# A change to a kernel

A Trainium2 kernel in raw Bass. Each change is traced through the code before it is run; then its result is given, and at the end why.

## The inputs

The reference program's inputs, by name, type and shape:

~~~text
L0_attn_hidden_states: float32 [8, 512, 128]
L0_attn_Wq: float32 [128, 256]
L0_attn_Wk: float32 [128, 256]
L0_attn_Wv: float32 [128, 128]
L0_attn_Wo: float32 [128, 128]
L0_ffn_Wg: float32 [128, 512]
L0_ffn_bg: float32 [512]
L0_ffn_Wu: float32 [128, 512]
L0_ffn_bu: float32 [512]
L0_ffn_Wd: float32 [512, 128]
L0_ffn_bd: float32 [128]
L0_ffn_Wq: float32 [128, 512]
L0_ffn_keys: float32 [4, 64, 2, 64]
L0_ffn_down_embed: float32 [512, 128]
L0_ffn_up_embed: float32 [512, 128]
L1_attn_norm1_w: float32 [128]
L1_attn_norm2_w: float32 [128]
L1_attn_in_proj_w: float32 [128, 512]
L1_attn_in_proj_b: float32 [512]
L1_attn_conv_w: float32 [256, 1, 3]
L1_attn_conv_b: float32 [256]
L1_attn_dt_w: float32 [256, 64]
L1_attn_dt_b: float32 [64]
L1_attn_bp_w: float32 [256, 64]
L1_attn_bp_b: float32 [64]
L1_attn_cp_w: float32 [256, 64]
L1_attn_cp_b: float32 [64]
L1_attn_s2i_w: float32 [64, 256]
L1_attn_s2i_b: float32 [256]
L1_attn_D_param: float32 [256]
L1_attn_out_w: float32 [256, 128]
L1_attn_out_b: float32 [128]
L1_attn_gate_w: float32 [128, 4]
L1_attn_gate_b: float32 [4]
L1_attn_e_w1: float32 [4, 128, 512]
L1_attn_e_b1: float32 [4, 512]
L1_attn_e_w2: float32 [4, 512, 128]
L1_attn_e_b2: float32 [4, 128]
L1_ffn_Wqkv: float32 [6, 128, 3072]
L1_ffn_q_scale: float32 [6, 64]
L1_ffn_k_scale: float32 [6, 64]
L1_ffn_Wo: float32 [6, 1024, 128]
L1_ffn_ln_g: float32 [6, 128]
L1_ffn_ln_b: float32 [6, 128]
L1_ffn_W1: float32 [6, 128, 682]
L1_ffn_b1: float32 [6, 682]
L1_ffn_W2: float32 [6, 341, 128]
L1_ffn_b2: float32 [6, 128]
~~~

## The kernel

This version passes the check below. Parts that the changes do not touch are left out, as marked.

~~~python
from contextlib import ExitStack
import numpy as np
import concourse.bass as bass
from concourse import mybir
from concourse.alu_op_type import AluOpType as ALU
ACT = mybir.ActivationFunctionType
F32 = mybir.dt.float32
BF16 = mybir.dt.bfloat16
AX = mybir.AxisListType
P = 128
SEQS, SEQ = 8, 512
TILE = 128
TILES = SEQ // TILE
DEPTH = 6
HEADS, DH = 16, 64
HALF = DH // 2
LOOK = 32
BAND = LOOK + TILE
FF = 341
FCH = [(0, 128), (128, 128), (256, FF - 256)]
QK_SCALE = 8.0
NORM_MIN = 1e-12
LN_SHIFT = 20
W_QK = 0
W_V = W_QK + 2 * HEADS * DH
W_O = W_V + HEADS * DH
W_1 = W_O + HEADS * DH
W_2 = W_1 + 2 * FF
W_P = W_2 + 3 * P
PAR = {"qA": 0, "qB": 1, "kA": 2, "kB": 3, "g": 4, "b": 5, "b1": 6, "b2": 12}
W_END = W_P + 13
class Signal:
    def __init__(self, sem, per=0):
        self.sem, self.per, self.n = sem, per, 0
    def up(self, ins):
        ins.then_inc(self.sem, 1)
        self.n += 1
    def wait(self, eng, n, turn=0):
        eng.wait_ge(self.sem, turn * self.per + n if self.per else n)
    def wait_own(self, eng, turn=0):
        self.wait(eng, self.n, turn)
    def full(self):
        assert self.n == self.per, (self.n, self.per)
def network(nc, xf, w_dram, tab_dram, const, depth, seqs):
    with ExitStack() as ctx:
        def sb(name, shape, dt=F32):
            return ctx.enter_context(nc.sbuf_tensor("c_" + name, shape, dt))
        def ps(name, shape, dt=F32):
            return ctx.enter_context(nc.psum_tensor("c_" + name, shape, dt))
        def sig(name, per=0):
            return Signal(ctx.enter_context(nc.semaphore("c_" + name)), per)
        ident, ones_mean, ones_head, col = const.ident, const.mean, const.head, const.col
        W = sb("W", [P, W_END])
        base = sb("base", [P, 4, SEQ])
        TC = sb("TC", [P, 2, 2, SEQ])
        TS = sb("TS", [P, 2, 2, SEQ])
        xs = sb("xs", [P, SEQ])
        ab = sb("ab", [P, 2, 2, SEQ])
        sq = sb("sq", [P, 2, SEQ])
        lnr = sb("lnr", [P, SEQ])
# ... lines 61 to 64 left out
        QK = sb("QK", [P, 2, 4, 2, SEQ])
        V = sb("V", [P, TILES, HEADS * DH])
        OT = sb("OT", [P, HEADS // 2, SEQ])
        mx = sb("mx", [P, 2, 4])
        nb = sb("nb", [P, 2, 4])
        sums = sb("sums", [P, 2, 4])
# ... lines 71 to 82 left out
        S = ps("S", [P, 4, 512])
        PAB = ps("PAB", [P, 2, 512])
        PT = ps("PT", [P, 512])
        PX = ps("PX", [P, 512])
        def wqk(kind, g, half):
            c = W_QK + ((kind * 4 + g) * 2 + half) * P
            return W[:, c:c + P]
        def par(name, k=0):
            return W[:, W_P + PAR[name] + k:W_P + PAR[name] + k + 1]
        NS = 16
        weights_in = sig("weights_in")
        base_in = sig("base_in")
        layer_done = sig("layer_done", 1)
        tables = sig("tables", 8)
        zeroed = sig("zeroed")
        shifted = sig("shifted", 2)
        projected = sig("projected", 8)
        copied = sig("copied", 8)
        summed = sig("summed", 8)
        logs = sig("logs", 8)
        rinvs = sig("rinvs", 8)
        prods = sig("prods", 16)
# ... lines 105 to 138 left out
        with nc.Block() as block:
            @block.sync
            def _(sp):
                sp.dma_start(base[:, :, :], tab_dram).then_inc(base_in.sem, 16)
                with sp.Fori(0, depth) as l:
                    layer_done.wait(sp, 0, l * seqs)
                    sp.dma_start(W[:, :], w_dram[bass.ds(l, 1), :, :].rearrange("a p c -> (a p) c")).then_inc(weights_in.sem, 16)
            @block.gpsimd
            def _(pool):
                zeroed.up(nc.gpsimd.memset(Pb[:, :, :, 0:128], 0.0))
                zeroed.up(nc.gpsimd.memset(x1[:, 0:1], 0.0))
                def rotate(u, turn):
                    prods.wait(pool, 2 * u + 2, turn)
                    if u >= 2:
                        qk_ready.wait(pool, u - 1, turn)
                    r = rot[:, u % 2]
                    rotated.up(nc.gpsimd.tensor_tensor(r[:, 0, :], tc_[:, 0, :], ts_[:, 1, :], ALU.subtract))
                    rotated.up(nc.gpsimd.tensor_tensor(r[:, 1, :], tc_[:, 1, :], ts_[:, 0, :], ALU.add))
                def normalise(n, turn):
                    rs_ready.wait(pool, n + 1, turn)
                    lo = 96 if n % 4 else 128
                    p = Pb[:, n % 2, :, lo:]
                    r = rs[:, n % 2, :].unsqueeze(2).broadcast_to([P, 4, 96 + BAND - lo])
                    p_ready.up(nc.gpsimd.tensor_tensor(p, p, r, ALU.mult))
                with pool.Fori(0, depth) as l:
                    with pool.Fori(0, seqs) as s:
                        turn = l * seqs + s
                        for q in (rotated, p_ready):
                            q.n = 0
                        rotate(0, turn)
                        rotate(1, turn)
                        for n in range(NS):
                            normalise(n, turn)
                            if n // 4 < 3 and n % 4 == 1:
                                rotate(2 * (n // 4) + 2, turn)
                            if n // 4 < 3 and n % 4 == 3:
                                rotate(2 * (n // 4) + 3, turn)
                        rotated.full()
                        p_ready.full()
            @block.scalar
            def _(act):
                nc.scalar.preload_act_table_set("natural_log_exp_and_others")
                def halves(u, turn):
                    projected.wait(act, u + 1, turn)
                    if u >= 2:
                        prods.wait(act, 2 * u - 2, turn)
                    if u >= 1:
                        summed.wait(act, u, turn)
                    nc.scalar.activation(ab[:, u % 2], PAB[:, :, :], ACT.Copy)
                    copied.up(nc.scalar.activation(sq[:, :, :], PAB[:, :, :], ACT.Square))
                def inverse_norm(u, turn):
                    summed.wait(act, u + 1, turn)
                    if u >= 2:
                        qk_ready.wait(act, u - 1, turn)
                    if u >= 1:
                        rinvs.wait(act, u, turn)
                    logs.up(nc.scalar.activation(lnr[:, :], PAB[:, 0, :], ACT.Ln, bias=col["tiny"], scale=float(2 ** LN_SHIFT)))
                    logs.wait(act, u + 1, turn)
                    rinvs.up(nc.scalar.activation(rinv[:, u % 2], lnr[:, :], ACT.Exp, bias=col["shift"], scale=-0.5))
                def v_copy(i, turn):
                    v_done.wait(act, i + 1, turn)
                    src = (PT, PX)[i % 2]
                    v_copied.up(nc.scalar.activation(V[:, i // 2, (i % 2) * 512:(i % 2) * 512 + 512], src[:, :], ACT.Copy))
                def exp(n, turn):
                    nb_ready.wait(act, n + 1, turn)
                    if n >= 2:
                        pt_done.wait(act, n - 1, turn)
                        rs_ready.wait(act, n - 1, turn)
                    lo = 0 if n % 4 else LOOK
                    for j in range(4):
                        e = nc.scalar.activation(Pb[:, n % 2, j, 96 + lo:], S[:, j, lo:BAND], ACT.Exp,
                                                 bias=nb[:, n % 2, j:j + 1], scale=QK_SCALE, accum_out=sums[:, n % 2, j:j + 1])
                    exps.up(e)
                def prev_copy(n, turn):
                    if n % 4:
                        pt_done.wait(act, n + 1, turn)
                        if n >= 2:
                            pv_done.wait(act, n - 1, turn)
                        px_copied.up(nc.scalar.activation(PT2s[:, n % 2], PX[:, 256:384].rearrange("p (j q) -> p j q", j=4), ACT.Copy))
                def out_copy(n, turn):
                    g, t = n // 4, n % 4
                    pv_done.wait(act, n + 1, turn)
                    po_copied.up(nc.scalar.activation(OT[:, 2 * g:2 * g + 2, t * TILE:(t + 1) * TILE],
                                                      PX[:, 0:256].rearrange("p (j q) -> p j q", j=2), ACT.Copy))
                zeroed.wait(act, 2)
                with act.Fori(0, depth) as l:
                    with act.Fori(0, seqs) as s:
                        turn = l * seqs + s
                        act.wait_ge(weights_in.sem, l * 16 + 16)
                        mine = (copied, logs, rinvs, v_copied, exps, px_copied, po_copied, squared, lnv, rstd_ready, gelus)
                        for q in mine:
# ... lines 230 to 266 left out
            def _(pe):
                def proj(u, turn):
                    kind, g = unit[u]
                    if u == 0:
                        shifted.wait(pe, 2, turn)
                    else:
                        copied.wait(pe, u, turn)
                        logs.wait(pe, u, turn)
                    nc.tensor.matmul(PAB[:, 0, :], wqk(kind, g, 0), xs[:, :], start=True, stop=True)
                    projected.up(nc.tensor.matmul(PAB[:, 1, :], wqk(kind, g, 1), xs[:, :], start=True, stop=True))
                def sumsq(u, turn):
                    copied.wait(pe, u + 1, turn)
                    nc.tensor.matmul(PAB[:, 0, :], ones_head, sq[:, 0, :], start=True, stop=False)
                    summed.up(nc.tensor.matmul(PAB[:, 0, :], ones_head, sq[:, 1, :], start=False, stop=True))
                def v_proj(i, turn):
                    if i >= 2:
                        v_copied.wait(pe, i - 1, turn)
                    t, h = i // 2, i % 2
                    v_done.up(nc.tensor.matmul((PT, PX)[h][:, :], xs[:, t * TILE:(t + 1) * TILE],
                                               W[:, W_V + h * 512:W_V + h * 512 + 512], start=True, stop=True))
                def scores(n, turn):
# ... lines 288 to 290 left out
                    if n >= 1:
                        exps.wait(pe, n, turn)
                    lo = 0 if t else LOOK
                    k0 = t * TILE - LOOK + lo
                    for j in range(4):
# ... lines 296 to 302 left out
                def turn_probs(n, turn):
                    p_ready.wait(pe, n + 1, turn)
                    if n >= 1:
                        pt_copied.wait(pe, n, turn)
                        po_copied.wait(pe, n, turn)
                    else:
                        v_copied.wait(pe, 8, turn)
                    for j in range(4):
# ... lines 311 to 331 left out
                with pe.Fori(0, depth) as l:
                    with pe.Fori(0, seqs) as s:
                        turn = l * seqs + s
                        pe.wait_ge(weights_in.sem, l * 16 + 16)
                        mine = (projected, summed, v_done, s_done, pt_done, pv_done, wo_done, mean_done, var_done, hg_done, w2_done)
                        for q in mine:
# ... lines 338 to 383 left out
            def _(dve):
                def products(u, turn):
                    kind = unit[u][0]
                    copied.wait(dve, u + 1, turn)
                    if u >= 1:
                        rotated.wait(dve, 2 * u, turn)
                    prods.up(nc.vector.tensor_tensor(tc_[:, :, :], ab[:, u % 2], TC[:, kind], ALU.mult))
                    prods.up(nc.vector.tensor_tensor(ts_[:, :, :], ab[:, u % 2], TS[:, kind], ALU.mult))
                def finish(u, turn):
                    kind, g = unit[u]
                    rotated.wait(dve, 2 * u + 2, turn)
                    rinvs.wait(dve, u + 1, turn)
                    r = rinv[:, u % 2].unsqueeze(1).broadcast_to([P, 2, SEQ])
                    qk_ready.up(nc.vector.scalar_tensor_tensor(out=QK[:, kind, g], in0=r, scalar=1.0 / NORM_MIN,
                                                               in1=rot[:, u % 2], op0=ALU.min, op1=ALU.mult))
                def row_max(n, turn):
                    s_done.wait(dve, n + 1, turn)
                    lo = 0 if n % 4 else LOOK
                    maxed.up(nc.vector.tensor_reduce(mx[:, n % 2], S[:, :, lo:BAND], AX.X, ALU.max))
                    maxed.wait(dve, n + 1, turn)
                    if n >= 2:
                        exps.wait(dve, n - 1, turn)
                    nb_ready.up(nc.vector.tensor_scalar(nb[:, n % 2], mx[:, n % 2], -QK_SCALE, None, ALU.mult))
                def inv_sum(n, turn):
                    exps.wait(dve, n + 1, turn)
                    if n >= 2:
                        p_ready.wait(dve, n - 1, turn)
                    rs_ready.up(nc.vector.reciprocal(rs[:, n % 2], sums[:, n % 2]))
                def pt_copy(n, turn):
                    pt_done.wait(dve, n + 1, turn)
                    if n >= 2:
                        pv_done.wait(dve, n - 1, turn)
                    pt_copied.up(nc.vector.tensor_copy(PTs[:, n % 2], PT[:, :].rearrange("p (j q) -> p j q", j=4)))
                dve.wait_ge(base_in.sem, 16)
                zeroed.wait(dve, 2)
                with dve.Fori(0, depth) as l:
                    dve.wait_ge(weights_in.sem, l * 16 + 16)
                    for kind in range(2):
                        for half in range(2):
                            c = par("kA" if kind else "qA", half)
                            tables.up(nc.vector.tensor_scalar(TC[:, kind, half], base[:, 2 * kind], c, None, ALU.mult))
                            tables.up(nc.vector.tensor_scalar(TS[:, kind, half], base[:, 2 * kind + 1], c, None, ALU.mult))
                    with dve.Fori(0, seqs) as s:
                        turn = l * seqs + s
                        tables.wait(dve, 8, l)
                        mine = (layer_done, shifted, prods, qk_ready, maxed, nb_ready, rs_ready, pt_copied, x1_ready,
                                xs2_ready, centred, xnorm, xn_ready, h_ready)
                        for q in mine:
# ... lines 432 to 470 left out
                        w2_done.wait(dve, 1, turn)
                        layer_done.up(nc.vector.scalar_tensor_tensor(out=src[:, 1:SEQ + 1], in0=PT[:, :], scalar=par("b2"),
                                                                     in1=x1[:, 1:SEQ + 1], op0=ALU.add, op1=ALU.add))
                        layer_done.wait(dve, 1, turn)
                        for q in mine:
                            q.full()
A_Q = 0
A_K = A_Q + HEADS * 32
A_V = A_K + HEADS * 32
A_O = A_V + P
A_G = A_O + P
A_U = A_G + 512
A_D = A_U + 512
A_DOWN = A_D + 512
A_UP = A_DOWN + 512
A_WQT = A_UP + 512
A_KEYS = A_WQT + 512
A_BG = A_KEYS + 256
A_BU = A_BG + 4
A_BD = A_BU + 4
A_END = A_BD + 1
BIG = 1e30
TOP = 8
SPAN = {0: 0, 1: 512, 3: 896, 2: 1024}
SPANS = 1280
def level0(nc, x, w_dram, const, seqs):
    with ExitStack() as ctx:
        def sb(name, shape, dt=F32):
            return ctx.enter_context(nc.sbuf_tensor("a_" + name, shape, dt))
        def sig(name, per=0):
            return Signal(ctx.enter_context(nc.semaphore("a_" + name)), per)
        ident, ones_mean, ones_head, col = const.ident, const.mean, const.head, const.col
        W = sb("W", [P, A_END])
        Wsim = sb("Wsim", [P, 512])
        cen = sb("cen", [P, SEQ])
        csq = sb("csq", [P, SEQ])
        lnv_ = sb("lnv", [P, SEQ])
        rstd = sb("rstd", [P, SEQ])
        xn = sb("xn", [P, SEQ])
        QT = sb("QT", [P, 4, SEQ])
        KT = sb("KT", [P, 4, SEQ])
        V = sb("V", [P, TILES, HEADS, 9])
        AT = sb("AT", [P, 2, SPANS])
# ... lines 514 to 521 left out
        Z = sb("Z", [P, 4])
# ... lines 523 to 527 left out
        D = sb("D", [P, 4, TOP, 64])
        E = sb("E", [P, 4, 512])
        pacc = sb("pacc", [P, 512])
        tot = sb("tot", [P, 1])
        rest = sb("rest", [P, 1])
        M = sb("M", [P, TILES, 512])
        MT = sb("MT", [P, 4, SEQ])
# ... lines 535 to 539 left out
        hT = sb("hT", [P, 4, SEQ])
        gate = sb("gate", [P, SEQ])
        sgate = sb("sgate", [P, SEQ])
        B = ctx.enter_context(nc.psum_tensor("a_B", [P, 8, 512], F32))
        PD = 31 * TILES
        w_in = sig("w_in")
        ones_set = sig("ones_set")
        folded = sig("folded")
        wsim_ready = sig("wsim_ready")
        out_done = sig("out_done", 1)
        mean_done = sig("mean_done", 1)
        centred = sig("centred", 1)
        squared = sig("squared", 1)
        var_done = sig("var_done", 1)
        lnv = sig("lnv", 1)
        rstd_ready = sig("rstd_ready", 1)
        xn_ready = sig("xn_ready", 1)
        act_job = sig("act_job", 9)
        act_out = sig("act_out", 9)
# ... lines 559 to 563 left out
        av_done = sig("av_done", HEADS)
        peer = sig("peer", PD)
        ex8_ready = sig("ex8_ready", TILES)
        e_ready = sig("e_ready", TILES)
# ... lines 568 to 593 left out
        def bank(who, i):
            return B[:, (0 if who == "act" else 3) + i % 3, :]
        with nc.Block() as block:
            @block.sync
            def _(sp):
                sp.dma_start(W[:, :], w_dram).then_inc(w_in.sem, 16)
            @block.gpsimd
            def _(pool):
                ones_set.up(nc.gpsimd.memset(V[:, :, :, :], 1.0))
                both = const.tri.unsqueeze(1).broadcast_to([P, 2, P])
                with pool.Fori(0, seqs) as turn:
                    masked.n = 0
                    for h in range(HEADS):
                        weighed.wait(pool, h + 1, turn)
                        a = AT[:, h % 2, 0:1024].rearrange("p (i t) -> p i t", i=2)[:, :, 0:P]
                        b = AT[:, h % 2, 896:1152].rearrange("p (i t) -> p i t", i=2)
                        masked.up(nc.gpsimd.tensor_tensor(a, a, both, ALU.mult))
                        masked.up(nc.gpsimd.tensor_tensor(b, b, both, ALU.mult))
                    masked.full()
            @block.scalar
            def _(act):
                nc.scalar.preload_act_table_set("natural_log_exp_and_others")
                folded.wait(act, 2)
                wsim_ready.up(nc.scalar.activation(Wsim[:, 0:256], B[:, 0, 0:256], ACT.Copy))
                wsim_ready.up(nc.scalar.activation(Wsim[:, 256:512], B[:, 1, 0:256], ACT.Copy))
                ones_set.wait(act, 1)
                def routing(t, turn):
                    dlt_ready.wait(act, t + 1, turn)
                    ex8_ready.up(nc.scalar.activation(ex8[:, :, :], dlt[:, :, :], ACT.Exp))
                    d_ready.wait(act, t + 1, turn)
                    for h in range(4):
                        mm = nc.scalar.activation(E[:, h, :], D[:, h].rearrange("p a b -> p (a b)"), ACT.Exp, bias=nmax[:, h:h + 1])
                    e_ready.up(mm)
                with act.Fori(0, seqs) as turn:
                    mine = (squared, lnv, rstd_ready, act_out, weighed, ex8_ready, e_ready, gs_ready, oT_ready, mt_ready, gate_ready)
                    for q in mine:
                        q.n = 0
                    centred.wait(act, 1, turn)
                    squared.up(nc.scalar.activation(csq[:, :], cen[:, :], ACT.Square))
                    var_done.wait(act, 1, turn)
                    lnv.up(nc.scalar.activation(lnv_[:, :], B[:, 7, :], ACT.Ln, bias=col["eps5"]))
                    lnv.wait(act, 1, turn)
                    rstd_ready.up(nc.scalar.activation(rstd[:, :], lnv_[:, :], ACT.Exp, scale=-0.5))
                    for i, (_, what, b) in enumerate(for_act):
                        act_job.wait(act, i + 1, turn)
                        src = bank("act", i)
                        if what == "q":
                            act_out.up(nc.scalar.activation(QT[:, b, :], src, ACT.Copy))
                        elif what == "v":
                            act_out.up(nc.scalar.activation(V[:, :, :, 0:8].rearrange("p t h d -> p (t h) d"),
                                                            src.rearrange("p (a d) -> p a d", d=8), ACT.Copy))
                        else:
                            act_out.up(nc.scalar.activation(sg[:, b, :], src, ACT.Silu))
                    for h in range(HEADS):
                        scored.wait(act, h + 1, turn)
                        if h >= 2:
                            av_done.wait(act, h - 1, turn)
                        s = 3 * (h % 2)
                        weighed.up(nc.scalar.activation(AT[:, h % 2, :], B[:, s:s + 3, :].rearrange("p a b -> p (a b)")[:, 0:SPANS],
                                                        ACT.Square, scale=0.25))
                        if h % 4 == 3:
                            routing(h // 4, turn)
                    for c in range(4):
                        gate_done.wait(act, c + 1, turn)
                        gs_ready.up(nc.scalar.activation(gs[:, c, :], B[:, c, :], ACT.Silu, bias=W[:, A_BG + c:A_BG + c + 1]))
                    oT_done.wait(act, 1, turn)
                    oT_ready.up(nc.scalar.activation(oT[:, :], B[:, 0, :], ACT.Copy))
                    for t in range(TILES):
                        mt_done.wait(act, t + 1, turn)
                        mt_ready.up(nc.scalar.activation(MT[:, :, t * TILE:(t + 1) * TILE],
                                                         B[:, 6 + t % 2, :].rearrange("p (b t) -> p b t", b=4), ACT.Copy))
                    ffn_done.wait(act, 1, turn)
                    gate_ready.up(nc.scalar.activation(sgate[:, :], B[:, 2, :], ACT.Silu, bias=W[:, A_BD:A_BD + 1]))
                    for q in mine:
                        q.full()
            @block.tensor
            def _(pe):
                pe.wait_ge(w_in.sem, 16)
                for p in range(2):
                    r = slice(64 * p, 64 * p + 64)
# ... lines 674 to 678 left out
                with pe.Fori(0, seqs) as turn:
# ... lines 680 to 682 left out
                    xin = x[:, bass.ds(turn * SEQ, SEQ)]
                    out_done.wait(pe, 0, turn)
                    mean_done.up(nc.tensor.matmul(B[:, 6, :], ones_mean, xin, start=True, stop=True))
                    squared.wait(pe, 1, turn)
# ... lines 687 to 689 left out
                    for who, what, b in jobs:
                        if who == "act":
# ... lines 692 to 694 left out
                            n_act += 1
                        else:
                            if n_dve >= 3:
                                dve_out.wait(pe, n_dve - 2, turn)
# ... lines 699 to 701 left out
                        if what in "qk":
                            c = (A_Q if what == "q" else A_K) + b * P
                            mm = nc.tensor.matmul(dst, W[:, c:c + P], xn[:, :], start=True, stop=True)
                        elif what == "v":
# ... lines 706 to 708 left out
                        elif what == "sim":
                            mm = nc.tensor.matmul(dst, xn[:, tok], Wsim[:, :], start=True, stop=True)
                        else:
                            mm = nc.tensor.matmul(dst, xn[:, tok], W[:, A_DOWN:A_DOWN + 512], start=True, stop=True)
                        (act_job if who == "act" else dve_job).up(mm)
                    def head_scores(h):
                        if h < 2:
                            act_out.wait(pe, 9, turn)
                            dve_out.wait(pe, 8, turn)
                        else:
                            weighed.wait(pe, h - 1, turn)
                        r = slice(32 * (h % 4), 32 * (h % 4) + 32)
# ... lines 721 to 726 left out
                    def head_values(h):
                        masked.wait(pe, 2 * h + 2, turn)
                        for t in range(TILES):
                            dst = B[:, 6 + t // 2, (t % 2) * 144 + h * 9:(t % 2) * 144 + h * 9 + 9]
                            for i in range(t + 1):
                                a = SPAN[i] + (t - i) * TILE
                                mm = nc.tensor.matmul(dst, AT[:, h % 2, a:a + TILE], V[:, i, h, :], start=i == 0, stop=i == t)
                        av_done.up(mm)
# ... lines 735 to 771 left out
            def _(dve):
                def route(t, turn):
# ... lines 774 to 812 left out
                                                               op0=ALU.mult, op1=ALU.add))
                    peer.wait_own(dve, turn)
                    peer.up(nc.vector.tensor_reduce(tot[:, :], pacc[:, :], AX.X, ALU.add))
                    peer.wait_own(dve, turn)
                    peer.up(nc.vector.tensor_scalar(rest[:, :], tot[:, :], -1.0, 4.0, ALU.mult, ALU.add))
                    peer.wait_own(dve, turn)
                    peer.up(nc.vector.tensor_tensor(pacc[:, 511:512], pacc[:, 511:512], rest[:, :], ALU.add))
                    peer.wait_own(dve, turn)
                    m_ready.up(nc.vector.tensor_tensor(M[:, t, :], pacc[:, :], sg[:, t, :], ALU.mult))
                with dve.Fori(0, seqs) as turn:
                    peer.per = PD
                    mine = (centred, xn_ready, dve_out, d_ready, dlt_ready, m_ready, den_ready, rden_ready, o_ready, h_ready, gated, out_done)
                    for q in mine + (peer,):
                        q.n = 0
                    xin = x[:, bass.ds(turn * SEQ, SEQ)]
                    mean_done.wait(dve, 1, turn)
                    centred.up(nc.vector.tensor_tensor(cen[:, :], xin, B[:, 6, :], ALU.subtract))
                    rstd_ready.wait(dve, 1, turn)
                    xn_ready.up(nc.vector.tensor_tensor(xn[:, :], cen[:, :], rstd[:, :], ALU.mult))
                    for i, (_, what, b) in enumerate(for_dve):
                        dve_job.wait(dve, i + 1, turn)
                        dst = KT[:, b, :] if what == "k" else sim[:, b].rearrange("p g k -> p (g k)")
                        dve_out.up(nc.vector.tensor_copy(dst, bank("dve", i)))
                    dve_out.wait(dve, 8, turn)
                    act_out.wait(dve, 9, turn)
                    nc.vector.memset(tot[:, :], 0.0)
                    for t in range(TILES):
                        route(t, turn)
                    av_done.wait(dve, HEADS, turn)
                    O = [B[:, 6 + b, 0:288].rearrange("p (a d) -> p a d", d=9) for b in range(2)]
# ... lines 843 to 857 left out
                    gated.wait(dve, 1, turn)
                    out_done.up(nc.vector.tensor_tensor(xin, xin, gate[:, :], ALU.add))
                    for q in mine:
                        q.full()
                    peer.full()
STATES, EXPERTS, HID = 64, 4, 512
B_IN = 0
B_DT = B_IN + 512
B_BP = B_DT + 2 * STATES
B_CP = B_BP + 2 * STATES
B_OUT = B_CP + 2 * STATES
B_GW = B_OUT + 2 * P
# ... lines 870 to 873 left out
B_GB = B_B2 + P
B_LT = B_GB + TILES * EXPERTS
B_SEL = B_LT + TILES * EXPERTS * EXPERTS
B_P = B_SEL + EXPERTS * P
BP = {"inb": 0, "conv": 4, "convb": 10, "dtb": 12, "bpb": 13, "cpb": 14, "s2ib": 15, "D": 17, "outb": 19, "n1": 20, "n2": 21, "b1": 22}
B_END = B_P + 22 + EXPERTS * 4
def level1(nc, x, xf, s1, w_dram, const, seqs):
    with ExitStack() as ctx:
        def sb(name, shape, dt=F32):
            return ctx.enter_context(nc.sbuf_tensor("b_" + name, shape, dt))
        def sig(name, per=0):
            return Signal(ctx.enter_context(nc.semaphore("b_" + name)), per)
        ident, ones_mean, ones_head, col = const.ident, const.mean, const.head, const.col
        T = [P, SEQ]
        W = sb("W", [P, B_END])
        cen, csq, lns, rstd, xn, nr, h1 = (sb(n, T) for n in ("cen", "csq", "lns", "rstd", "xn", "nr", "h1"))
        xc = sb("xc", [P, 2, 2 + SEQ])
        ca = sb("ca", [P, 2, SEQ])
        cb = sb("cb", [P, 2, SEQ])
        sgt = sb("sgt", [P, 2, SEQ])
        xm = sb("xm", [P, 2, SEQ])
        S = [STATES, SEQ]
        dt_, omd, db, st, y, yc, ysq, yln, yrs, yn = (sb(n, S) for n in ("dt", "omd", "db", "st", "y", "yc", "ysq", "yln", "yrs", "yn"))
        u1 = sb("u1", [P, 2, SEQ])
        u2 = sb("u2", [P, 2, SEQ])
        x2, x2sq, nr2, h2 = (sb(n, T) for n in ("x2", "x2sq", "nr2", "h2"))
        TE = TILES * EXPERTS
        lg, ls, ex, exs, rank, sel, wt = (sb(n, [P, TE]) for n in ("lg", "ls", "ex", "exs", "rank", "sel", "wt"))
        mxl, zz, rz = (sb(n, [P, TILES]) for n in ("mxl", "zz", "rz"))
        gt, eq = (sb(n, [P, TE, EXPERTS]) for n in ("gt", "eq"))
        wT = sb("wT", [EXPERTS, SEQ])
        gl = sb("gl", [P, 3, SEQ])
        wb = sb("wb", [P, EXPERTS, SEQ])
        hw = sb("hw", [P, 3, SEQ])
        B = ctx.enter_context(nc.psum_tensor("b_B", [P, 8, 512], F32))
        def par(name, k=0, rows=P):
            c = B_P + BP[name] + k
            return W[0:rows, c:c + 1]
        NK = EXPERTS * 4
        w_in = sig("w_in")
        zeroed = sig("zeroed")
        out_done = sig("out_done", 1)
        sums = sig("sums", 6)
        sq_ready = sig("sq_ready", 4)
        lnd = sig("lnd", 4)
        inv = sig("inv", 4)
        cen_ready = sig("cen_ready", 2)
        xn_ready = sig("xn_ready", 1)
        xf_ready = sig("xf_ready", 1)
        n_ready = sig("n_ready", 4)
        in_done = sig("in_done", 4)
        xc_ready = sig("xc_ready", 2)
        gates = sig("gates", 2)
        conv = sig("conv", 6)
        xm_ready = sig("xm_ready", 2)
        dbc = sig("dbc", 3)
        dt_ready = sig("dt_ready", 1)
        ssm = sig("ssm", 5)
# ... lines 932 to 946 left out
        eo_used = sig("eo_used", NK)
        step = sig("step", 1)
        with nc.Block() as block:
            @block.sync
            def _(sp):
                sp.dma_start(W[:, :], w_dram).then_inc(w_in.sem, 16)
            @block.gpsimd
            def _(pool):
                zeroed.up(nc.gpsimd.memset(xc[:, :, 0:2], 0.0))
                zeroed.up(nc.gpsimd.memset(xf[:, :].rearrange("p (s t) -> p s t", s=seqs)[:, :, 0:1], 0.0))
                with pool.Fori(0, seqs) as turn:
                    xf_ready.n = 0
                    xn_ready.wait(pool, 1, turn)
                    xf_ready.up(nc.gpsimd.tensor_copy(xf[:, bass.ds(turn * (SEQ + 1) + 1, SEQ)], xn[:, :]))
                    xf_ready.full()
            @block.scalar
            def _(act):
                nc.scalar.preload_act_table_set("natural_log_exp_and_others")
                act.wait_ge(w_in.sem, 16)
                with act.Fori(0, seqs) as turn:
                    mine = (sq_ready, lnd, inv, gates, xm_ready, dt_ready, ex_ready, gelus)
                    for q in mine:
                        q.n = 0
                    def inverse_root(out, ln_out, src, eps, n):
                        sums.wait(act, n, turn)
                        lnd.up(nc.scalar.activation(ln_out, src, ACT.Ln, bias=eps))
                        lnd.wait_own(act, turn)
                        inv.up(nc.scalar.activation(out, ln_out, ACT.Exp, scale=-0.5))
                    cen_ready.wait(act, 1, turn)
                    sq_ready.up(nc.scalar.activation(csq[:, :], cen[:, :], ACT.Square))
                    inverse_root(rstd[:, :], lns[:, :], B[:, 1, :], col["eps5"], 2)
                    xn_ready.wait(act, 1, turn)
                    sq_ready.up(nc.scalar.activation(csq[:, :], xn[:, :], ACT.Square))
                    inv.wait(act, 1, turn)
                    inverse_root(nr[:, :], lns[:, :], B[:, 2, :], col["eps6"], 3)
                    for b in range(2):
                        in_done.wait(act, 3 + b, turn)
                        gates.up(nc.scalar.activation(sgt[:, b, :], B[:, 5 + b, :], ACT.Sigmoid, bias=par("inb", 2 + b)))
                    for b in range(2):
                        conv.wait(act, 3 * b + 3, turn)
                        xm_ready.up(nc.scalar.activation(xm[:, b, :], ca[:, b, :], ACT.Silu, bias=par("convb", b)))
                    dbc.wait(act, 1, turn)
                    dt_ready.up(nc.scalar.activation(dt_[:, :], B[0:STATES, 0, :], ACT.Sigmoid, bias=par("dtb", 0, STATES)))
                    cen_ready.wait(act, 2, turn)
                    sq_ready.up(nc.scalar.activation(ysq[:, :], yc[:, :], ACT.Square))
                    inverse_root(yrs[:, :], yln[:, :], B[0:STATES, 4, :], col["eps5"][0:STATES, :], 5)
                    x2_ready.wait(act, 1, turn)
                    sq_ready.up(nc.scalar.activation(x2sq[:, :], x2[:, :], ACT.Square))
                    inverse_root(nr2[:, :], lns[:, :], B[:, 0, :], col["eps6"], 6)
                    ls_ready.wait(act, 1, turn)
                    ex_ready.up(nc.scalar.activation(ex[:, :], ls[:, :], ACT.Exp))
                    for k in range(NK):
                        hid.wait(act, k + 1, turn)
                        if k >= 3:
                            hw_ready.wait(act, k - 2, turn)
                        gelus.up(nc.scalar.activation(gl[:, k % 3, :], B[:, k % 3, :], ACT.Gelu, bias=par("b1", k)))
                    for q in mine:
                        q.full()
            @block.tensor
            def _(pe):
                pe.wait_ge(w_in.sem, 16)
                with pe.Fori(0, seqs) as turn:
                    mine = (sums, in_done, dbc, s2i, out_p, logits, wt_done, wb_done, hid, eo_used)
                    for q in mine:
                        q.n = 0
                    mean_s = const.mean64
                    out_done.wait(pe, 0, turn)
                    sums.up(nc.tensor.matmul(B[:, 0, :], ones_mean, x[:, bass.ds(turn * SEQ, SEQ)], start=True, stop=True))
                    sq_ready.wait(pe, 1, turn)
# ... lines 1016 to 1052 left out
                    def result(k):
                        hw_ready.wait(pe, k + 1, turn)
                        eo_used.up(nc.tensor.matmul(B[:, 7, :], W[:, B_W2 + k * P:B_W2 + (k + 1) * P], hw[:, k % 3, :],
                                                    start=False, stop=k == NK - 1, skip_group_check=True))
# ... lines 1057 to 1059 left out
                        hid.up(nc.tensor.matmul(B[:, k % 3, :], W[:, B_W1 + k * P:B_W1 + (k + 1) * P], h2[:, :], start=True, stop=True))
                        if k >= 2:
                            result(k - 2)
                    result(NK - 2)
                    result(NK - 1)
                    for q in mine:
                        q.full()
            @block.vector
            def _(dve):
                dve.wait_ge(w_in.sem, 16)
                zeroed.wait(dve, 2)
                TT, STT, TSC = nc.vector.tensor_tensor, nc.vector.scalar_tensor_tensor, nc.vector.tensor_scalar
                with dve.Fori(0, seqs) as turn:
                    mine = (cen_ready, xn_ready, n_ready, xc_ready, conv, ssm, u_ready, x2_ready, ls_ready, route, wT_ready, wb_ready,
                            hw_ready, out_done)
                    for q in mine:
                        q.n = 0
                    sums.wait(dve, 1, turn)
                    cen_ready.up(TT(cen[:, :], x[:, bass.ds(turn * SEQ, SEQ)], B[:, 0, :], ALU.subtract))
                    inv.wait(dve, 1, turn)
                    xf_ready.wait(dve, 0, turn)
                    xn_ready.up(TT(xn[:, :], cen[:, :], rstd[:, :], ALU.mult))
                    xn_ready.wait(dve, 1, turn)
# ... lines 1083 to 1148 left out
                    route.wait_own(dve, turn)
                    route.up(nc.vector.reciprocal(rz[:, :], zz[:, :]))
                    route.wait_own(dve, turn)
                    route.up(TT(wt[:, :].rearrange("p (t e) -> p t e", t=TILES), exs[:, :].rearrange("p (t e) -> p t e", t=TILES),
                                rz[:, :].unsqueeze(2).broadcast_to([P, TILES, EXPERTS]), ALU.mult))
                    wt_done.wait(dve, 1, turn)
                    wT_ready.up(nc.vector.tensor_copy(wT[:, :], B[0:EXPERTS, 2, :]))
# ... lines 1156 to 1164 left out
                    eo_used.wait(dve, NK, turn)
                    out_done.up(TT(s1[:, bass.ds(turn * SEQ, SEQ)], x2[:, :], B[:, 7, :], ALU.add))
                    for q in mine:
                        q.full()
C_ID, C_MEAN, C_HEAD, C_M64, C_TRI, C_COL = (i * P for i in range(6))
COLS = {"tiny": 2.0 ** -64, "shift": LN_SHIFT / 2 * float(np.log(2.0)), "eps5": 1e-5, "eps6": 1e-6}
C_END = C_COL + len(COLS)
class Constants:
    def __init__(self, c32, c16):
        self.ident = c32[:, C_ID:C_ID + P]
        self.mean = c32[:, C_MEAN:C_MEAN + P]
        self.head = c32[:, C_HEAD:C_HEAD + P]
        self.mean64 = c32[0:STATES, C_M64:C_M64 + P]
        self.tri = c32[:, C_TRI:C_TRI + P]
        self.col = {n: c32[:, C_COL + i:C_COL + i + 1] for i, n in enumerate(COLS)}
        self.identb = c16[:, 0:P]
        self.mask = c16[:, P:P + BAND]
def keep(nc, pairs):
    with ExitStack() as ctx:
        stored = ctx.enter_context(nc.semaphore("kept"))
        with nc.Block() as block:
            @block.sync
            def _(sp):
                for dram, sbuf in pairs:
                    sp.dma_start(dram, sbuf).then_inc(stored, 16)
                sp.wait_ge(stored, 16 * len(pairs))
def result(nc, x_kept, s1_kept, xf, out_dram, seqs):
    with ExitStack() as ctx:
        def sb(name):
            return ctx.enter_context(nc.sbuf_tensor("d_" + name, [P, seqs * SEQ], F32))
        def sig(name):
            return Signal(ctx.enter_context(nc.semaphore("d_" + name)))
        x, s1, g = sb("x"), sb("s1"), sb("g")
        loads = [ctx.enter_context(nc.semaphore(f"d_load{i}")) for i in range(seqs)]
        gates, prod, total, stored = sig("silu"), sig("product"), sig("total"), sig("stored")
        part = [slice(i * SEQ, (i + 1) * SEQ) for i in range(seqs)]
        with nc.Block() as block:
            @block.scalar
            def _(act):
                for i in range(seqs):
                    f = xf[:, i * (SEQ + 1) + 1:(i + 1) * (SEQ + 1)]
                    gates.up(nc.scalar.activation(g[:, part[i]], f, ACT.Silu))
            @block.vector
            def _(dve):
                for i in range(seqs):
                    gates.wait(dve, i + 1)
                    dve.wait_ge(loads[i], 32)
                    prod.up(nc.vector.tensor_tensor(g[:, part[i]], g[:, part[i]], s1[:, part[i]], ALU.mult))
                    prod.wait(dve, i + 1)
                    total.up(nc.vector.tensor_tensor(g[:, part[i]], g[:, part[i]], x[:, part[i]], ALU.add))
            @block.sync
            def _(sp):
                for i in range(seqs):
                    sp.dma_start(s1[:, part[i]], s1_kept[:, part[i]]).then_inc(loads[i], 16)
                    sp.dma_start(x[:, part[i]], x_kept[:, part[i]]).then_inc(loads[i], 16)
                for i in range(seqs):
                    total.wait(sp, i + 1)
                    sp.dma_start(out_dram[:, part[i]], g[:, part[i]]).then_inc(stored.sem, 16)
                sp.wait_ge(stored.sem, 16 * seqs)
def program(nc, x_dram, wa, wb, wc, tab, c32_dram, c16_dram, out_dram):
    with ExitStack() as ctx:
        def sb(name, shape, dt=F32, at=ctx):
            return at.enter_context(nc.sbuf_tensor(name, shape, dt))
# ... lines 1228 to 1230 left out
        x_kept = nc.dram_tensor("x_kept", (P, SEQS * SEQ), F32).ap()
        s1_kept = nc.dram_tensor("s1_kept", (P, SEQS * SEQ), F32).ap()
        loaded = ctx.enter_context(nc.semaphore("loaded"))
# ... lines 1234 to 1239 left out
                def _(sp):
                    sp.dma_start(x[:, :], x_dram).then_inc(loaded, 16)
                    sp.dma_start(c32[:, :], c32_dram).then_inc(loaded, 16)
                    sp.dma_start(c16[:, :], c16_dram).then_inc(loaded, 16)
                    sp.wait_ge(loaded, 48)
# ... lines 1245 to 1249 left out
def rows(a):
    return a.reshape(-1, P, a.shape[1]).transpose(1, 0, 2).reshape(P, -1)
def pack_level0(d):
    W = np.zeros((P, A_END), np.float32)
# ... lines 1254 to 1267 left out
    W[:, A_BD] = f["bd"]
    return W
def pack_level1(d):
    W = np.zeros((P, B_END), np.float32)
# ... lines 1272 to 1281 left out
    W[:, B_GB:B_GB + TILES * EXPERTS] = np.tile(a["gate_b"], (P, TILES))
    before = np.tril(np.ones((EXPERTS, EXPERTS)), -1).reshape(1, -1)
    W[:, B_LT:B_LT + TILES * EXPERTS * EXPERTS] = np.tile(before, (P, TILES))
    for e in range(EXPERTS):
        W[e, B_SEL + e * P:B_SEL + (e + 1) * P] = 1
    def put(name, block, height=P):
        c = B_P + BP[name]
        W[0:height, c:c + block.shape[1]] = block
# ... lines 1290 to 1295 left out
    put("b1", a["e_b1"].reshape(EXPERTS * 4, P).T)
    return W
def pack_network(d):
    a = {n[7:]: v for n, v in d.items() if n.startswith("L1_ffn_")}
    W = np.zeros((DEPTH, P, W_END), np.float32)
# ... lines 1301 to 1311 left out
    for i, name in enumerate(("qA", "qB", "kA", "kB")):
        s = a["q_scale" if i < 2 else "k_scale"]
        h = HALF * (i % 2)
        W[:, :, W_P + PAR[name]] = np.tile(s[:, h:h + HALF], (1, 4))
    W[:, :, W_P + PAR["g"]] = a["ln_g"]
    W[:, :, W_P + PAR["b"]] = a["ln_b"]
    W[:, :, W_P + PAR["b2"]] = a["b2"]
    return W
def rotary_tables():
    f = np.float32
    half = np.arange(0, DH, 2, dtype=f)
    inv_freq = f(1.0) / f(10000.0) ** (half / f(DH))
    t = np.arange(SEQ, dtype=f)
    angle = t[:, None] * inv_freq[None, :]
    base = (half + f(0.4 * DH)) / f(1.4 * DH)
    scale = base[None, :] ** ((t - f(SEQ // 2)) / f(LOOK // 2))[:, None]
    c, s = np.cos(angle), np.sin(angle)
    tables = np.stack([c * scale, s * scale, c / scale, s / scale]).astype(f)
    return np.tile(tables.transpose(2, 0, 1), (4, 1, 1))
def constants():
    c = np.zeros((P, C_END), np.float32)
    c[:, C_ID:C_ID + P] = np.eye(P)
    c[:, C_MEAN:C_MEAN + P] = 1.0 / P
    c[:, C_HEAD:C_HEAD + P] = np.kron(np.eye(4), np.ones((HALF, HALF)))
    c[:, C_M64:C_M64 + P] = 1.0 / STATES
    c[:, C_TRI:C_TRI + P] = np.triu(np.ones((P, P)))
    for i, v in enumerate(COLS.values()):
        c[:, C_COL + i] = v
    return c
def constants16():
    import ml_dtypes
    i, k = np.arange(P)[:, None], np.arange(BAND)[None, :]
    mask = np.where((k >= i) & (k <= i + LOOK), 0.0, -BIG)
    return np.concatenate([np.eye(P), mask], 1).astype(ml_dtypes.bfloat16)
def kernel(**inputs):
# ... lines 1347 to 1361 left out
    for name, a in arrays.items():
        a = np.ascontiguousarray(a)
        given[f"in_{name}"] = a
        args.append(nc.dram_tensor(f"in_{name}", a.shape, mybir.dt.from_np(a.dtype), kind="ExternalInput").ap())
    out = nc.dram_tensor("out", (P, SEQS * SEQ), F32, kind="ExternalOutput").ap()
# ... lines 1367 to 1371 left out
~~~

## The check

Each version is built for the chip and then run in the instruction-level simulator with its race detector on. The run must end, and the outputs must be finite and agree with the reference within bounds. A version can fail by a data race, a semaphore race, a deadlock, NaN or inf, wrong values, a read of memory that it has not written, or a refusal by the build. The simulator fills memory that was never written with NaN and refuses most reads of bytes that still belong to an earlier tile. The race detector takes semaphore waits and drains, with what follows from them, as order. Queue order serves between TensorE's matmuls and transposes, except in the row-tile case below; on another engine it does not order a compute instruction's write after an earlier compute instruction's read, whatever the distance. It also counts as data races, when nothing orders them, two engines on one PSUM bank and 32-partition quadrant, reads included; two matmuls from different row tiles of one tiling mode into one bank and quadrant; and two Pool instructions in which different Q7 cores both read or both write the same 16 partitions, the cores being counted from each operand's start partition. A wait on an engine's compute instruction covers its earlier compute instructions. Most reads of SBUF or PSUM bytes last written under another tensor's name are refused, padding included.

## Change 1, to the kernel above

~~~diff
--- before.py
+++ after.py
@@ -30,13 +30,17 @@
 PAR = {"qA": 0, "qB": 1, "kA": 2, "kB": 3, "g": 4, "b": 5, "b1": 6, "b2": 12}
 W_END = W_P + 13
 class Signal:
-    def __init__(self, sem, per=0):
-        self.sem, self.per, self.n = sem, per, 0
+    def __init__(self, sem, per=0, primed=0):
+        self.sem, self.per, self.primed, self.n = sem, per, primed, 0
+    def prime(self, ins):
+        assert self.primed
+        ins.then_inc(self.sem, 1)
     def up(self, ins):
         ins.then_inc(self.sem, 1)
         self.n += 1
     def wait(self, eng, n, turn=0):
-        eng.wait_ge(self.sem, turn * self.per + n if self.per else n)
+        assert n + self.primed > 0
+        eng.wait_ge(self.sem, turn * self.per + (n + self.primed) if self.per else n)
     def wait_own(self, eng, turn=0):
         self.wait(eng, self.n, turn)
     def full(self):
@@ -47,8 +51,8 @@
             return ctx.enter_context(nc.sbuf_tensor("c_" + name, shape, dt))
         def ps(name, shape, dt=F32):
             return ctx.enter_context(nc.psum_tensor("c_" + name, shape, dt))
-        def sig(name, per=0):
-            return Signal(ctx.enter_context(nc.semaphore("c_" + name)), per)
+        def sig(name, per=0, primed=0):
+            return Signal(ctx.enter_context(nc.semaphore("c_" + name)), per, primed)
         ident, ones_mean, ones_head, col = const.ident, const.mean, const.head, const.col
         W = sb("W", [P, W_END])
         base = sb("base", [P, 4, SEQ])
@@ -92,7 +96,7 @@
         NS = 16
         weights_in = sig("weights_in")
         base_in = sig("base_in")
-        layer_done = sig("layer_done", 1)
+        layer_done = sig("layer_done", 1, 1)
         tables = sig("tables", 8)
         zeroed = sig("zeroed")
         shifted = sig("shifted", 2)
@@ -414,6 +418,7 @@
                     if n >= 2:
                         pv_done.wait(dve, n - 1, turn)
                     pt_copied.up(nc.vector.tensor_copy(PTs[:, n % 2], PT[:, :].rearrange("p (j q) -> p j q", j=4)))
+                layer_done.prime(nc.vector.memset(mx[:, :, :], 0.0))
                 dve.wait_ge(base_in.sem, 16)
                 zeroed.wait(dve, 2)
                 with dve.Fori(0, depth) as l:
@@ -497,8 +502,8 @@
     with ExitStack() as ctx:
         def sb(name, shape, dt=F32):
             return ctx.enter_context(nc.sbuf_tensor("a_" + name, shape, dt))
-        def sig(name, per=0):
-            return Signal(ctx.enter_context(nc.semaphore("a_" + name)), per)
+        def sig(name, per=0, primed=0):
+            return Signal(ctx.enter_context(nc.semaphore("a_" + name)), per, primed)
         ident, ones_mean, ones_head, col = const.ident, const.mean, const.head, const.col
         W = sb("W", [P, A_END])
         Wsim = sb("Wsim", [P, 512])
@@ -546,7 +551,7 @@
         ones_set = sig("ones_set")
         folded = sig("folded")
         wsim_ready = sig("wsim_ready")
-        out_done = sig("out_done", 1)
+        out_done = sig("out_done", 1, 1)
         mean_done = sig("mean_done", 1)
         centred = sig("centred", 1)
         squared = sig("squared", 1)
@@ -881,8 +886,8 @@
     with ExitStack() as ctx:
         def sb(name, shape, dt=F32):
             return ctx.enter_context(nc.sbuf_tensor("b_" + name, shape, dt))
-        def sig(name, per=0):
-            return Signal(ctx.enter_context(nc.semaphore("b_" + name)), per)
+        def sig(name, per=0, primed=0):
+            return Signal(ctx.enter_context(nc.semaphore("b_" + name)), per, primed)
         ident, ones_mean, ones_head, col = const.ident, const.mean, const.head, const.col
         T = [P, SEQ]
         W = sb("W", [P, B_END])
@@ -902,6 +907,7 @@
         mxl, zz, rz = (sb(n, [P, TILES]) for n in ("mxl", "zz", "rz"))
         gt, eq = (sb(n, [P, TE, EXPERTS]) for n in ("gt", "eq"))
         wT = sb("wT", [EXPERTS, SEQ])
+        spare = sb("spare", [P, 1])
         gl = sb("gl", [P, 3, SEQ])
         wb = sb("wb", [P, EXPERTS, SEQ])
         hw = sb("hw", [P, 3, SEQ])
@@ -912,14 +918,14 @@
         NK = EXPERTS * 4
         w_in = sig("w_in")
         zeroed = sig("zeroed")
-        out_done = sig("out_done", 1)
+        out_done = sig("out_done", 1, 1)
         sums = sig("sums", 6)
         sq_ready = sig("sq_ready", 4)
         lnd = sig("lnd", 4)
         inv = sig("inv", 4)
         cen_ready = sig("cen_ready", 2)
         xn_ready = sig("xn_ready", 1)
-        xf_ready = sig("xf_ready", 1)
+        xf_ready = sig("xf_ready", 1, 1)
         n_ready = sig("n_ready", 4)
         in_done = sig("in_done", 4)
         xc_ready = sig("xc_ready", 2)
@@ -953,6 +959,7 @@
             @block.gpsimd
             def _(pool):
                 zeroed.up(nc.gpsimd.memset(xc[:, :, 0:2], 0.0))
+                xf_ready.prime(nc.gpsimd.memset(spare[:, :], 0.0))
                 zeroed.up(nc.gpsimd.memset(xf[:, :].rearrange("p (s t) -> p s t", s=seqs)[:, :, 0:1], 0.0))
                 with pool.Fori(0, seqs) as turn:
                     xf_ready.n = 0
@@ -1066,6 +1073,7 @@
                         q.full()
             @block.vector
             def _(dve):
+                out_done.prime(nc.vector.memset(rz[:, :], 0.0))
                 dve.wait_ge(w_in.sem, 16)
                 zeroed.wait(dve, 2)
                 TT, STT, TSC = nc.vector.tensor_tensor, nc.vector.scalar_tensor_tensor, nc.vector.tensor_scalar
~~~

### Trace

1. The diff, hunk by hunk.
 - `Signal` gains `primed`, a `prime` method that increments without touching `n`, an assert `n + self.primed > 0`, and a wait value of `turn * per + (n + primed)`.
 - `network`: `sig` takes `primed`.
 - `network`: `layer_done = sig("layer_done", 1, 1)`.
 - `network`, VectorE: `layer_done.prime(nc.vector.memset(mx[:, :, :], 0.0))` before the `base_in` wait. It writes mx, [P, 2, 4].
 - `level0`: `sig` takes `primed`.
 - `level0`: `out_done = sig("out_done", 1, 1)`.
 - `level1`: `sig` takes `primed`.
 - `level1`: new tensor `spare`, [P, 1] F32, 4 bytes per partition.
 - `level1`: `out_done` and `xf_ready` become primed.
 - `level1`, GpSimd: `xf_ready.prime(nc.gpsimd.memset(spare[:, :], 0.0))` between two zeroing memsets.
 - `level1`, VectorE: `out_done.prime(nc.vector.memset(rz[:, :], 0.0))` at the start of the block.

2. The `Signal` arithmetic. For an unprimed signal with `per`, the value is `turn * per + n + 0`, the same as before. For a primed one every target rises by 1, and the semaphore must carry one extra increment from a `prime` call. `up` and `full` are untouched: `n` counts only the increments of a turn, and `full` asserts 1 == 1 for a per of 1. So each primed signal needs exactly one `prime`.

3. Does the new assert trip when the kernel is traced? Printed waits with a literal 0 are `layer_done.wait(sp, 0, l * seqs)`, `out_done.wait(pe, 0, turn)` in `level0`, the same in `level1`, and `xf_ready.wait(dve, 0, turn)`. All four signals are primed, so n + primed is 1. Computed arguments at their least: `prods.wait(act, 2 * u - 2)` at u = 2 gives 2, `qk_ready.wait(..., u - 1)` at u = 2 gives 1, `exps.wait(dve, n - 1)` at n = 2 gives 1, `dve_out.wait(pe, n_dve - 2)` at 3 gives 1, `weighed.wait(pe, h - 1)` at h = 2 gives 1, `hw_ready.wait(act, k - 2)` at k = 3 gives 1. The printed lines do not trip it. The waits in the left-out part of `route` and elsewhere are not visible, and nothing is concluded from them.

4. `layer_done` in `network`. The VectorE memset raises it to 1. SyncE at l = 0 waits for 0 * 1 + 0 + 1 = 1, which the memset meets without needing weights. With seqs = 8, the DMA of layer 1 waits for 8 + 1 = 9: the prime plus the 8 increments of layer 0. The last layer, l = 5, waits for 41 = 1 + 40. On VectorE the closing `layer_done.wait(dve, 1, turn)` is for turn + 2, and after turn + 1 `up`s the semaphore holds turn + 2. At turn 0 that is 2, at turn 47 it is 49. The chain moves, and every increment comes from VectorE.

5. Can the mx memset race with later writers or readers of mx? The first is `tensor_reduce(mx[:, n % 2], ...)` on the same engine. Between them, VectorE executes `dve.wait_ge(weights_in.sem, l * 16 + 16)`, and the DMA behind that semaphore was issued only after `layer_done` reached 1, which is the completion of the memset. A real semaphore path therefore orders the two writes. The memset needs no input; [P, 2, 4] F32 in SBUF is a legal VectorE output.

6. `level1`, GpSimd and `xf_ready`. The prime follows the xc memset and precedes the xf memset. `spare` has one writer and no reader, so no byte of it is ever consumed; the three memsets write three different tensors, all starting at partition 0. `xf_ready` at turn 0: VectorE waits for 0 + 0 + 1 = 1, met by the prime, then writes xn; GpSimd waits `xn_ready` 1, copies, and raises it to 2. At turn 1 VectorE waits for 2, which is the copy of turn 0, so xn is not overwritten early. At turn 7 it waits for 8 = prime + 7 copies. The rule that xn is free before being rewritten is kept.

7. `level1`, `out_done`. The rz memset raises it to 1. TensorE's turn 0 wait is for 1, turn 1 for 2, turn 7 for 8; the `up` at the end of each VectorE turn supplies them. The rz memset is before the loop and the first other writer is `nc.vector.reciprocal(rz[:, :], zz[:, :])`. Between them stand `sums.wait(dve, 1, turn)`, whose matmul is issued after TensorE saw `out_done` at 1, so the memset has completed. No reader of rz precedes the reciprocal among printed lines. `memset` is placed ahead of `w_in`, but it reads nothing from W.

8. `level0`, `out_done`. The constructor makes it primed, so who primes it? The diff has no `prime` call in `level0`: the hunk offsets agree, since the hunk at old line 546 maps to 551 and the next, old 881, maps to 886, both +5. No line was inserted in between, where the whole of the `level0` blocks lies, and the old code had no `prime` method that a left-out line could call.

9. Running `level0` turn 0 by hand. TensorE, after its `w_in` wait and the folding matmuls, reaches `out_done.wait(pe, 0, turn)`: target 0 * 1 + (0 + 1) = 1. The semaphore is 0. Its only printed increment is `out_done.up(nc.vector.tensor_tensor(xin, xin, gate[:, :], ALU.add))` at the end of VectorE's turn.

10. Can VectorE reach that line? Its turn begins with `mean_done.wait(dve, 1, turn)`, target 1. `mean_done.up` is the matmul into `B[:, 6, :]`, the line right after TensorE's blocked wait, and the engine takes its stream in order. So `mean_done` stays 0, `centred` never rises, ScalarE stops at `centred.wait(act, 1, turn)`, and GpSimd stops at `weighed.wait(pool, 1, turn)`. Could the old code have used 0 here as a free pass? Yes: at turn 0 the old target was 0, met at once. The new target of 1 has no supplier, so the cycle TensorE → VectorE → TensorE is closed at turn 0.

11. Remaining place: legality and space. `spare` adds 4 bytes per partition before any padding, a small growth. GpSimd and VectorE memsets into SBUF are ordinary operations.

12. Weighing. The primed counts in `network` and `level1` balance on every printed wait, and their memsets are ordered by semaphores. In `level0` the target was raised without an initial increment. That fault is certain on every schedule, since no timing can produce the first increment; the assert is only a possibility in unseen lines. The forecast is that the first turn of `level0` never starts: TensorE waits for `out_done` at 1 while VectorE waits for `mean_done`, and the run ends as a deadlock.

Verdict before the run: it deadlocks (chance of passing: 2 in 100).

### Result

The version deadlocked.

~~~text
DeadlockException: Deadlock detected!
simulate(): machine quiescent with 12 timeline(s) still parked — deadlock:
  Core 0: DVE waits for PE, PE waits for DVE.
  The program has branches, so an instruction said to be still to come may never run.
  Core 0: DVE is stuck at I-3673 (FusedRegOps, just before kernel.py:834): a_mean_done (Sem106) is 0 and must be >= 1. PE I-388 (Matmult, kernel.py:690) would add 1, but comes 1 instruction after I-3665, where PE is stuck.
  Core 0: PE is stuck at I-3665 (FusedRegOps, just before kernel.py:690): a_out_done (Sem105) is 0 and must be >= 1. DVE I-1250 (TensorTensor, kernel.py:864) would add 1, but comes 232 instructions after I-3673, where DVE is stuck.
  Core 0: ACT is stuck at I-179 (Activation, kernel.py:637): a_centred (Sem10
~~~

## Trying a fix

Steps 8 to 10 found this fault: PE stuck at a_out_done 0, DVE at a_mean_done 0, each needing 1; ACT's line is cut. A repair that keeps `out_done` primed and TensorE's wait as it is must supply one completed increment before `level0`'s loop. VectorE, the later incrementer, can prime by clearing `tot`; `network` and `level1` already prime theirs.

~~~diff
--- before.py
+++ after.py
@@ -825,4 +825,5 @@
                     peer.wait_own(dve, turn)
                     m_ready.up(nc.vector.tensor_tensor(M[:, t, :], pacc[:, :], sg[:, t, :], ALU.mult))
+                out_done.prime(nc.vector.memset(tot[:, :], 0.0))
                 with dve.Fori(0, seqs) as turn:
                     peer.per = PD
~~~

The memset has no wait before it, so TensorE's turn 0 target of 1 is met; later turns find the prime plus one increment per finished turn. VectorE's `mean_done` wait follows TensorE's wait on the prime, which orders the early write of `tot` before the later ones. The failed run had got past tracing, so the new assert holds everywhere. A hidden second fault in `level1` or `network`, which had not yet run, is the main remaining risk. Chance of passing: 95 in 100.

The patched version passed the check.

The run confirms that the patched version ends without deadlock or race and with values within bounds; it was not run on a chip. The patch cures the fault and gives up no overlap and no part of the change. A VectorE memset of `rest` in the same place should serve as well. The forecast's "which had not yet run" rests on left-out lines, since the order of the levels is not printed.

## Why change 1 failed

The deciding rule is from the code: every signal declared primed needs one `prime`, issued outside the cycle that waits on it. Before the change, `out_done.wait(pe, 0, turn)` asked for 0 at turn 0 and passed at once; it guarded nothing there and let the first turn start. The Trainium skill's page Debugging Trainium Hangs gives unsatisfiable semaphore waits as a cause of hangs, so a chip would hang too (not run).

The trace in hindsight. The forecast before the run was right. Steps 8 to 10 decided it and hold: the missing `prime` in `level0`, the target of 1, and `mean_done` behind the blocked wait. The message also shows ScalarE parked on `a_centred`, as step 10 said.

The recount agrees: 9 and 41 for `layer_done`, 49 at turn 47, 8 for `xf_ready` at turn 7, and +5 on both sides of the `level0` blocks. The patched version's pass bears out the weighing of `network` and `level1` in step 12.

Step 9 places "the folding matmuls" before the wait, which rests on left-out lines. Step 3 left the unseen waits open; the new assert did not stop the build, since the simulator ran.

To carry over. When a signal gets an initial credit and its wait targets rise by one, check for each signal so declared that exactly one priming increment is issued outside the cycle that waits on it.
